# A change to a kernel

A Trainium2 kernel in Tile. Each change is traced through the code before it is run; then its result is given, and at the end why.

## The inputs

The reference program's inputs, by name, type and shape:

~~~text
x: float32 [16, 1024, 256]
adj: int32 [1024, 1024]
L0_gnn_W: float32 [256, 256]
L0_gnn_a: float32 [128]
L1_gnn_W: float32 [256, 256]
L1_gnn_a: float32 [512, 1]
L2_gnn_W: float32 [256, 256]
L2_gnn_a: float32 [4, 128]
L3_gnn_W: float32 [256, 256]
L3_gnn_a: float32 [512, 1]
~~~

## The kernel

This version passes the check below.

~~~python
import math
from contextlib import ExitStack
import concourse.bass as bass
import concourse.tile as tile
from concourse import mybir
from concourse._compat import with_exitstack
from concourse.masks import make_identity
F32 = mybir.dt.float32
BF16 = mybir.dt.bfloat16
I32 = mybir.dt.int32
U8 = mybir.dt.uint8
U16 = mybir.dt.uint16
AF = mybir.ActivationFunctionType
ALU = mybir.AluOpType
AX = mybir.AxisListType
PSUM = bass.MemoryType.PSUM
P = 128
EPS = 1e-5
SHIFT = 60.0
STREAMS = 4
WBUFS = 18
HBUFS = 6
FOUR = (-8, -8, -5, 0, 2, 1, 4, 5, 5, 5, 5, 3, 4.5, 5, 5, 5, 5, 6, 8, 8, 10)
SHORT = (-4, -4, -4, 0, 2, 1, 4, 5, 5, 5, 5, 3, 4.5, 5, 5, 5, 5, 6, 8, 8, 10)
ONE = (2, 2, 2, 3, 4, 3, 5, 7, 7, 7, 7, 4, 7, 8, 8, 8, 8, 8, 11, 11, 12)
SOON = (0, 0, 0, 1, 2, 1, 3, 4, 4, 5, 5, 2, 5, 6, 6, 7, 7, 7, 8, 8, 10)
FIRST = (-4, -4, -4, -2, -0.9, -1, -1, -0.8, -0.8, -0.8, -0.8, 0, 0, 1, 1, 1, 1, 1, 2, 2, 4)
TIGHT = (4, 4, 4, 5, 6, 5, 7, 8, 8, 8, 8, 6, 8, 9, 9, 9, 9, 9, 10, 10, 12)
LATE = (0, 0, 0, 1, 2, 1, 3, 4, 4, 4, 4, 2, 4, 5, 5, 5, 5, 5, 6, 6, 8)
LAYERS = [
    (4, 0.2, 0, 0),
    (1, 0.2, 0, 0),
    (4, 0.2, 128, 1),
    (1, 0.01, 0, 1),
]
@with_exitstack
def kernel_body(ctx: ExitStack, tc: tile.TileContext, x, adj, ws, avs, out):
    nc = tc.nc
    B, N, F = x.shape
    C = N // P
    K = F // P
    HALF = C // 2
    const = ctx.enter_context(tc.tile_pool(name="const", bufs=1))
    ident = const.tile([P, P], F32, name="ident")
    make_identity(nc, ident)
    neghalf = const.tile([P, C], F32, name="neghalf")
    nc.gpsimd.memset(neghalf, -0.5)
    half1 = const.tile([P, 1], F32, name="half1")
    nc.gpsimd.memset(half1, 0.5)
    ones = const.tile([P, P], F32, name="ones")
    nc.gpsimd.memset(ones, 1.0)
    identb = const.tile([P, P], BF16, name="identb")
    masks = [const.tile([P, C, N], U8, name=f"mask{i}") for i in range(2)]
    wx = []
    for l, (H, _, _, _) in enumerate(LAYERS):
        wx.append(const.tile([P, K, F + 2 * H], F32, name=f"wx{l}"))
    nbias = [const.tile([P, 1], F32, name=f"nbias{l}") for l in range(len(LAYERS))]
    rbias = [const.tile([P, 1], F32, name=f"rbias{l}") for l in range(len(LAYERS))]
    cbias = [const.tile([P, 1], F32, name=f"cbias{l}") for l in range(len(LAYERS))]
    shift60 = const.tile([P, 1], F32, name="shift60")
    nc.gpsimd.memset(shift60, SHIFT)
    warm = const.tile([P, 1], F32, name="warm")
    xpool = ctx.enter_context(tc.tile_pool(name="xpool", bufs=STREAMS))
    prep = ctx.enter_context(tc.tile_pool(name="prep", bufs=2))
    small = ctx.enter_context(tc.tile_pool(name="small", bufs=4))
    work = ctx.enter_context(tc.tile_pool(name="work", bufs=2))
    ps_g = ctx.enter_context(tc.tile_pool(name="ps_g", bufs=2, space=PSUM))
    ps = ctx.enter_context(tc.tile_pool(name="ps", bufs=4, space=PSUM))
    dram = ctx.enter_context(tc.tile_pool(name="dram", bufs=4, space=bass.MemoryType.DRAM))
    L = len(LAYERS)
    steps = order_of_steps(B, L)
    xs = {}
    state = [dict() for _ in steps]
    def bank(*shape):
        t = ps.tile([P, 512], F32, name="bank")
        n = math.prod(shape)
        if len(shape) == 1:
            return t[:, 0:n]
        names = "abc"[:len(shape)]
        return t[:, 0:n].rearrange(f"p ({' '.join(names)}) -> p {' '.join(names)}",
                                   **dict(zip(names, shape)))
    def heads_of(t, H):
        return t[..., 0:F + H].rearrange("p c (h d) -> p c h d", h=H)
    def load_weights(l, queue=nc.sync):
        H = LAYERS[l][0]
        for k in range(K):
            queue.dma_start(out=heads_of(wx[l], H)[:, k, :, 0:F // H],
                            in_=ws[l][k * P:(k + 1) * P, :].rearrange("p (h d) -> p h d", h=H))
    def weight_columns(l):
        H, slope, hs, _ = LAYERS[l]
        D = F // H
        st = {}
        def vectors(queue=nc.sync):
            st["a"] = work.tile([P, HALF, H, D], F32, name="w", bufs=WBUFS)
            queue.dma_start(
                out=st["a"][0:1, 2:4],
                in_=bass.AP(tensor=avs[l].tensor, offset=avs[l].offset,
                            ap=[[0, 1], [D, 2], [hs, H], [1, D]]))
        def spread():
            pa = bank(2, H, D)
            nc.tensor.matmul(pa.rearrange("p t h d -> p (t h d)"), lhsT=ones[0:1, :],
                             rhs=st["a"][0:1, 2:4].rearrange("p t h d -> p (t h d)"),
                             start=True, stop=True)
            nc.scalar.activation(st["a"][:, 0:2], pa, AF.Copy)
        def columns(ks=range(K)):
            for k in ks:
                for part in range(2):
                    prod = st["a"][:, 2 + part]
                    wk = heads_of(wx[l], H)[:, k]
                    nc.vector.tensor_mul(prod, wk[:, :, 0:D], st["a"][:, part])
                    nc.vector.tensor_reduce(
                        wk[:, :, D] if part else wx[l][:, k, F + H:F + 2 * H], prod, AX.X, ALU.add)
            if K - 1 not in ks:
                return
            st["sq"] = small.tile([P, K, H], F32, name="sq", bufs=1)
            wd = heads_of(wx[l], H)[:, :, :, D]
            nc.vector.tensor_tensor(st["sq"], wd, wd, op=ALU.mult)
        def bound():
            pn = bank(H)
            for k in range(K):
                nc.tensor.matmul(pn, lhsT=ones, rhs=st["sq"][:, k, :], start=(k == 0),
                                 stop=(k == K - 1))
            top = small.tile([P, 1], F32, name="top", bufs=1)
            nc.vector.tensor_reduce(top, pn, AX.X, ALU.max)
            nc.gpsimd.tensor_tensor(top, top, half1, op=ALU.pow)
            nc.gpsimd.tensor_scalar(cbias[l], top, 16.01, None, op0=ALU.mult)
            nc.gpsimd.tensor_scalar(nbias[l], top, -16.01 * slope, None, op0=ALU.mult)
            nc.gpsimd.tensor_scalar(rbias[l], top, -16.01 * (1.0 - slope), SHIFT,
                                    op0=ALU.mult, op1=ALU.add)
        return vectors, spread, columns, bound
    pairs = {}
    def mask_rows(c):
        st = {}
        def fetch_rows():
            st["raw"] = work.tile([P, N], I32, name="w", bufs=WBUFS)
            nc.sync.dma_start(out=st["raw"], in_=adj.rearrange("(p c) j -> p c j", p=P)[:, c])
        def sign():
            st["sgn"] = work.tile([P, 2, N], BF16, name="w", bufs=WBUFS)
            nc.vector.tensor_scalar(st["sgn"][:, 0], st["raw"], -1.0, 1.0, op0=ALU.max,
                                    op1=ALU.min)
        def turn():
            if c < HALF:
                if c % 2 == 0:
                    pairs[c // 2] = ps_g.tile([P, 2, C, P], BF16, name="g")
                pm = pairs[c // 2][:, c % 2]
            else:
                pm = ps.tile([P, C, P], BF16, name="bank")
            st["pm"] = pm
            sgn = st["sgn"][:, 0].rearrange("p (q c) -> p c q", c=C)
            for jc in range(C):
                nc.tensor.transpose(pm[:, jc, :], sgn[:, jc, :], identb)
        def positive():
            nc.vector.tensor_scalar(masks[0][:, :, c * P:(c + 1) * P], st["pm"], 0.0, None,
                                    op0=ALU.is_gt)
        def nonzero():
            nc.scalar.activation(masks[1][:, :, c * P:(c + 1) * P], st["pm"], AF.Square)
        return fetch_rows, sign, turn, positive, nonzero
    def load(b, parts=1):
        xs[b] = xpool.tile([P, C, F], F32, name="x")
        xb = x[b].rearrange("(p c) f -> p c f", p=P)
        for i in range(parts):
            q = slice(i * C // parts, (i + 1) * C // parts)
            nc.sync.dma_start(out=xs[b][:, q], in_=xb[:, q])
    def preparation(n):
        b, l = steps[n]
        H, slope, _, _ = LAYERS[l]
        D = F // H
        st = state[n]
        def stats(half):
            if half == 0:
                st["bn"] = small.tile([P, C, 6], F32, name="bn")
            bn = st["bn"]
            for c in range(half * HALF, (half + 1) * HALF):
                nc.vector.bn_stats(bn[:, c, :], xs[b][:, c, :])
            q = slice(half * HALF, (half + 1) * HALF)
            if n == 0:
                if half == 1:
                    combine_end(slice(0, HALF), nc.vector)
                combine(q, nc.vector)
            elif H == 1:
                combine(q, nc.gpsimd)
                combine_end(q, nc.gpsimd)
        def combine_all():
            if n == 0:
                combine_end(slice(HALF, C), nc.vector)
            elif H > 1:
                combine(slice(0, C), nc.gpsimd)
                combine_end(slice(0, C), nc.gpsimd)
        def combine(q, engine):
            bn = st["bn"]
            m0, s0, m1, s1 = (bn[:, q, i] for i in (1, 2, 4, 5))
            if q.start == 0:
                st["rstd"] = small.tile([P, C], F32, name="rstd")
                st["shift"] = small.tile([P, C], F32, name="shift")
                st["dev"] = small.tile([P, C], F32, name="dev")
            rstd, shift, dev = (st[i][:, q] for i in ("rstd", "shift", "dev"))
            engine.tensor_tensor(dev, m0, m1, op=ALU.subtract)
            engine.tensor_tensor(dev, dev, dev, op=ALU.mult)
            engine.tensor_scalar(dev, dev, 0.25, EPS, op0=ALU.mult, op1=ALU.add)
            engine.tensor_tensor(rstd, s0, s1, op=ALU.add)
            engine.tensor_scalar(rstd, rstd, 1.0 / F, None, op0=ALU.mult)
            engine.tensor_tensor(rstd, rstd, dev, op=ALU.add)
            nc.gpsimd.tensor_tensor(rstd, rstd, neghalf[:, q], op=ALU.pow)
            engine.tensor_tensor(shift, m0, m1, op=ALU.add)
        def combine_end(q, engine):
            rstd, shift = (st[i][:, q] for i in ("rstd", "shift"))
            engine.tensor_tensor(shift, shift, rstd, op=ALU.mult)
            engine.tensor_scalar(shift, shift, -0.5, None, op0=ALU.mult)
        def normalise(half):
            xn = st["xn", half] = prep.tile([P, K, HALF, P], F32, name="rows", bufs=HBUFS)
            for q in range(HALF):
                c = half * HALF + q
                nc.scalar.activation(xn[:, :, q, :],
                                     xs[b][:, c, :].rearrange("p (k i) -> p k i", k=K), AF.Relu,
                                     bias=st["shift"][:, c:c + 1], scale=st["rstd"][:, c:c + 1])
        def split(half):
            xn = st["xn", half].rearrange("p k q i -> p (k q i)").bitcast(U16)
            bits = prep.tile([P, 2, K * HALF * P], U16, name="rows", bufs=HBUFS)
            nc.scalar.activation(bits, xn.rearrange("p (n s) -> p s n", s=2), AF.Copy)
            st["turned", half] = prep.tile([P, 2, K * HALF, P], U16, name="rows", bufs=HBUFS)
            nc.sync.dma_start_transpose(
                out=st["turned", half].rearrange("p s n i -> p (s n) i"),
                in_=bits.rearrange("p s n -> p (s n)"))
        def merge(half):
            st["hT", half] = prep.tile([P, K, HALF * P], F32, name="rows", bufs=HBUFS)
            nc.scalar.activation(
                st["hT", half].rearrange("p k i -> p (k i)").bitcast(U16).rearrange(
                    "p (n s) -> p n s", s=2),
                st["turned", half].rearrange("p s n i -> p (n i) s"), AF.Copy)
        def transpose(half, k):
            if n > 1:
                (merge if k else split)(half)
                return
            if k == 0:
                st["hT", half] = prep.tile([P, K, HALF * P], F32, name="rows", bufs=HBUFS)
            pt = bank(HALF, P)
            for q in range(HALF):
                nc.tensor.transpose(pt[:, q, :], st["xn", half][:, k, q, :], ident)
            nc.scalar.activation(st["hT", half][:, k, :], pt.rearrange("p q i -> p (q i)"),
                                 AF.Copy)
        def project(c):
            if c == 0:
                st["whx"] = prep.tile([P, C, F + 2 * H], F32, name="whx", bufs=3)
                st["rcol"] = small.tile([P, C, H], F32, name="rcol")
            half, q = divmod(c, HALF)
            pw = bank(F + 2 * H)
            for k in range(K):
                nc.tensor.matmul(pw, lhsT=st["hT", half][:, k, q * P:(q + 1) * P],
                                 rhs=wx[l][:, k, :], start=(k == 0), stop=(k == K - 1))
            nc.scalar.activation(st["whx"][:, c, :], pw, AF.Copy)
            if q < HALF - 1:
                return
            s = slice(half * HALF, (half + 1) * HALF)
            wh = heads_of(st["whx"], H)[:, s]
            nc.scalar.activation(st["rcol"][:, s], wh[:, :, :, D], AF.Exp, bias=rbias[l],
                                 scale=1.0 - slope)
            nc.scalar.activation(wh[:, :, :, D], wh[:, :, :, D], AF.Exp, bias=nbias[l],
                                 scale=slope)
            nc.gpsimd.tensor_tensor(wh[:, :, :, 0:D], wh[:, :, :, 0:D],
                                    wh[:, :, :, D:D + 1].to_broadcast([P, HALF, H, D]),
                                    op=ALU.mult)
        def factors():
            gcol = st["gcol"] = small.tile([P, C, H], F32, name="gcol")
            nc.scalar.activation(gcol, st["whx"][:, :, F + H:F + 2 * H], AF.Relu, bias=cbias[l])
            nc.scalar.activation(gcol, gcol, AF.Exp, bias=shift60, scale=-(1.0 - slope))
        def rows():
            pt = bank(P)[0:C * H]
            nc.tensor.transpose(pt, st["gcol"].rearrange("p c h -> p (c h)"), ident)
            gT = small.tile([C * H, P], F32, name="gT", bufs=2)
            nc.scalar.activation(gT, pt, AF.Copy)
            st["grow"] = dram.tile([H, C, P], F32, name="grow")
            nc.sync.dma_start(out=st["grow"].rearrange("h c i -> c h i"), in_=gT)
        out = [lambda: stats(0), lambda: stats(1), combine_all, lambda: normalise(0), lambda: normalise(1)]
        for half in range(2):
            out += [lambda half=half, k=k: transpose(half, k) for k in range(K)]
            out += [lambda c=c: project(c) for c in range(half * HALF, (half + 1) * HALF)]
        out += [factors, rows, lambda: fetch_heads(n + 1), lambda: None]
        return [(at, piece) for at, piece in zip(agenda_of[n], out, strict=True)]
    def fetch(n, h):
        if n == 0 and h == 0:
            return
        gs = state[n]["gs", h] = work.tile([P, N], F32, name="gs", bufs=2)
        nc.sync.dma_start(out=gs, in_=state[n]["grow"][h].rearrange("c i -> (c i)")
                          .partition_broadcast(P))
    def broadcast(n, h):
        g = state[n]["g", h] = ps_g.tile([P, N], F32, name="g")
        if n == 0 and h == 0:
            for c in range(C):
                nc.tensor.transpose(g[:, c * P:(c + 1) * P],
                                    state[n]["gcol"][:, c, h:h + 1].to_broadcast([P, P]), ident)
            return
        nc.scalar.activation(g, state[n]["gs", h], AF.Copy)
    def weights(n, h, jc):
        w = state[n]["w", h, jc] = work.tile([P, N], F32, name="w", bufs=WBUFS)
        nc.vector.scalar_tensor_tensor(w, state[n]["g", h], state[n]["rcol"][:, jc, h:h + 1],
                                       masks[LAYERS[steps[n][1]][3]][:, jc, :],
                                       op0=ALU.max, op1=ALU.mult)
    def aggregate(n, h, i0, per):
        H = LAYERS[steps[n][1]][0]
        D = F // H
        st = state[n]
        if h == 0 and i0 == 0:
            st["y"] = work.tile([P, C, H, D + 1], F32, name="y")
        acc = bank(per, D + 1)
        cols = P // 2 if H > 1 else P
        for q in range(per):
            for jc in range(C):
                for o in range((i0 + q) * P, (i0 + q + 1) * P, cols):
                    nc.tensor.matmul(acc[o % P:o % P + cols, q, :],
                                     lhsT=st["w", h, jc][:, o:o + cols],
                                     rhs=st["whx"][:, jc, h * (D + 1):(h + 1) * (D + 1)], start=(jc == 0),
                                     stop=(jc == C - 1))
        if n == len(steps) - 1:
            b = steps[n][0]
            y = st["y"][:, i0, 0, 0:D]
            r = small.tile([P, 1], F32, name="rlast")
            nc.vector.reciprocal(r, acc[:, 0, D:D + 1])
            nc.vector.tensor_scalar(y, acc[:, 0, 0:D], r, 0.0, op0=ALU.mult, op1=ALU.max)
            nc.vector.tensor_add(xs[b][:, i0, :], xs[b][:, i0, :], y)
            nc.sync.dma_start(out=out[b].rearrange("(p c) f -> p c f", p=P)[:, i0],
                              in_=xs[b][:, i0, :])
            return
        nc.scalar.activation(st["y"][:, i0:i0 + per, h, :], acc, AF.Copy)
    def slack(n):
        return LAYERS[steps[n + 1][1]][0] == 1
    def finish(n):
        b, l = steps[n]
        H = LAYERS[l][0]
        D = F // H
        st = state[n]
        def views(half):
            s = slice(half * HALF, (half + 1) * HALF)
            return (xs[b][:, s, :].rearrange("p c (h d) -> p (c h) d", h=H),
                    st["y"][:, s, :, 0:D].rearrange("p c h d -> p (c h) d"),
                    st["r"][:, s, :].rearrange("p c h -> p (c h)"))
        def divide():
            st["r"] = small.tile([P, C, H], F32, name="r")
            nc.vector.reciprocal(st["r"], st["y"][:, :, :, D])
        def scaled(half):
            xh, yh, r = views(half)
            rb = r[:, :, None].to_broadcast([P, HALF * H, D])
            if l < L - 1:
                e = st["e", half] = prep.tile([P, HALF * H, D], F32, name="rows",
                                                    bufs=HBUFS)
                if H > 1 and slack(n):
                    nc.vector.scalar_tensor_tensor(e, yh, 0.0, rb, op0=ALU.min, op1=ALU.mult)
            nc.gpsimd.tensor_tensor(yh, yh, rb, op=ALU.mult)
            if l < L - 1 and not (H > 1 and slack(n)):
                nc.gpsimd.tensor_scalar(e, yh, 0.0, -3.0e38, op0=ALU.min, op1=ALU.max)
        def exponential(half):
            if l < L - 1:
                nc.scalar.activation(st["e", half], st["e", half], AF.Exp)
        def add(half):
            xh, yh, r = views(half)
            if l < L - 1:
                e = st["e", half]
                nc.vector.scalar_tensor_tensor(e, e, -1.0, yh, op0=ALU.add, op1=ALU.max)
                nc.gpsimd.tensor_add(xh, xh, e)
                return
            nc.vector.scalar_tensor_tensor(xh, yh, 0.0, xh, op0=ALU.max, op1=ALU.add)
        def store(half):
            nc.sync.dma_start(
                out=out[b].rearrange("(p c) f -> p c f", p=P)[:, half * HALF:(half + 1) * HALF],
                in_=xs[b][:, half * HALF:(half + 1) * HALF, :])
            if half == 1 and b + STREAMS < B:
                load(b + STREAMS)
        at = (0, 0, 0, 0, 1, 1, 1) if slack(n) and H > 1 else (0, 0, 1, 1, 2, 2, 3)
        return list(zip(at, (divide, lambda: scaled(0), lambda: scaled(1), lambda: exponential(0),
                             lambda: exponential(1), lambda: add(0), lambda: add(1)))) + (
                    [(4, lambda: store(0)), (4, lambda: store(1))] if l == L - 1 else [])
    def groups(n):
        if LAYERS[steps[n][1]][0] == 1:
            return [(0, i, 1) for i in range(C)]
        return [(h, i, HALF) for h in range(LAYERS[steps[n][1]][0]) for i in (0, HALF)]
    tiles = [(n, h, jc) for n, (b, l) in enumerate(steps) for h in range(LAYERS[l][0])
             for jc in range(C)]
    place = {t: i for i, t in enumerate(tiles)}
    done = {"tiles": 0, "g": 0, "gs": 0, "rows": 0, "free": 0, "prepared": 0}
    agenda = []
    def prepare(upto):
        while agenda and agenda[0][0] <= upto:
            _, n, piece, last = agenda.pop(0)
            piece()
            if last:
                done["prepared"] = n + 1
    def plan(n):
        new = preparation(n)
        agenda.extend((at, n, piece, i == len(new) - 1) for i, (at, piece) in enumerate(new))
        agenda.sort(key=lambda a: a[:2])
    def fetch_heads(below=0):
        done["rows"] = max(done["rows"], below)
        while done["gs"] < min(done["g"] + 2 * C, len(tiles)):
            n, h, _ = tiles[done["gs"]]
            if n >= done["rows"]:
                break
            fetch(n, h)
            done["gs"] += C
    def emit_heads(i):
        while done["g"] <= min(i + C // 2, done["tiles"] + C, len(tiles) - 1):
            n, h, _ = tiles[done["g"]]
            if n >= done["prepared"]:
                break
            broadcast(n, h)
            done["g"] += C
            fetch_heads()
    def emit_tiles(upto, must=False):
        while done["tiles"] < min(upto, len(tiles)):
            i = done["tiles"]
            if i == done["g"] and tiles[i][0] >= done["prepared"] and must:
                prepare(max(a[0] for a in agenda if a[1] == tiles[i][0]))
            emit_heads(i)
            if i >= done["g"]:
                return
            weights(*tiles[i])
            done["tiles"] += 1
    last, agenda_of = {}, []
    for n, (b, l) in enumerate(steps):
        free = -99
        if b % STREAMS in last:
            over = last[b % STREAMS] + 1
            free = 8 * over + (8 if l == 0 else 2 if LAYERS[steps[over][1]][0] == 1 else 4)
        last[b % STREAMS] = n
        start = 8 * (n - 2)
        kind = ONE if LAYERS[l][0] == 1 else SOON if n < 5 else FOUR
        if kind is FOUR and free > start + kind[0]:
            kind = SHORT
        if kind is ONE and free > start + kind[0]:
            kind = TIGHT
        if free > start + kind[0]:
            kind = LATE
            start = max(free, agenda_of[-1][0] + 5, start - LATE[7])
        agenda_of.append([start + k for k in kind] if n > 1 else FIRST)
        if n > 2:
            assert agenda_of[n][7] >= 8 * (n - 2)
            assert agenda_of[n][3] >= agenda_of[n - 1][12]
    ending = []
    later = {}
    with tc.manual_schedule():
        blocks = [mask_rows(c) for c in range(C)]
        layer = [weight_columns(l) for l in range(L)]
        layer[0][0](nc.scalar)
        load(0, 2)
        load_weights(0)
        for c in range(C):
            blocks[c][0]()
        load(1)
        load_weights(1)
        for i in range(2, STREAMS):
            load(i)
        nc.scalar.activation(warm, half1, AF.Exp)
        nc.vector.tensor_copy(identb, ident)
        layer[0][1]()
        first = [piece for _, piece in preparation(0)]
        order = (
            [first[0], first[1], first[3], lambda: layer[0][2](range(1)), first[2],
             lambda: layer[0][2](range(1, K)), first[5], first[6], first[4], layer[0][3]]
            + [blocks[c][1] for c in range(4)]
            + [first[7], first[8], blocks[0][2], blocks[4][1], blocks[5][1], blocks[0][3],
               first[9], first[10], blocks[1][2], blocks[6][1], blocks[7][1], blocks[1][3],
               first[11], first[12], blocks[2][2], blocks[0][4],
               lambda: prepare(-4), first[13], first[14], blocks[1][4], blocks[2][3],
               blocks[3][2], first[15], first[16], blocks[3][3]]
            + [first[17], blocks[4][2], first[18], first[19], lambda: emit_heads(0),
               blocks[5][2], blocks[6][2], blocks[4][3], blocks[4][4], blocks[5][3], blocks[5][4],
               blocks[6][3], blocks[7][2], blocks[2][4], blocks[3][4], blocks[7][3],
               lambda: prepare(-2), blocks[6][4], lambda: prepare(-1), blocks[7][4]])
        plan(1)
        planned = 2
        done["prepared"] = 1
        for piece in order:
            piece()
        emit_tiles(C, must=True)
        prepare(-0.5)
        for i in range(2, STREAMS):
            load_weights(i)
        for l, at in ((1, 1), (2, 8 * 3 + 3), (3, 8 * 5 + 3)):
            vectors, spread, columns, bound = layer[l]
            later[at] = vectors
            later[at + 1] = lambda spread=spread, columns=columns: (spread(), columns())
            later[at + 8] = bound
        for n in range(len(steps)):
            for k, (h, i0, per) in enumerate(groups(n)):
                while planned < len(steps) and min(
                        a[0] for a in agenda_of[planned:planned + 2]) <= 8 * n + k:
                    plan(planned)
                    planned += 1
                emit_tiles(place[n, h, C - 1] + 1, must=True)
                if i0 + per == C:
                    done["free"] = place[n, h, C - 1] + 1
                upto = min(done["tiles"] + (6 if per > 1 else 3), done["free"] + WBUFS)
                emit_heads(upto - 1 + (0 if per > 1 else C // 2))
                print("AUD", n, k, steps[n], done["tiles"] - place[n, h, 0], done["free"]+WBUFS-done["tiles"], flush=True)
                aggregate(n, h, i0, per)
                while ending and ending[0][0] <= k:
                    ending.pop(0)[1]()
                if 8 * n + k in later:
                    later[8 * n + k]()
                prepare(8 * n + k)
                emit_tiles(upto)
            for _, piece in ending:
                piece()
            ending = finish(n) if n < len(steps) - 1 else []
def order_of_steps(B, L):
    depth = B // STREAMS * L
    one = [[(k // L * STREAMS + s, k % L) for k in range(depth)] for s in range(STREAMS)]
    turns = [0, 1, 2, 0, 3, 1, 2] + [0, 3, 1, 0, 2, 1, 3, 2] * (depth // 2 - 2)
    turns += [0, 3, 1, 0, 2, 3, 1, 2, 3]
    return [one[s].pop(0) for s in turns]
_OUT = ((16, 1024, 256), "float32")
def kernel(**inputs):
    import numpy as np
    import concourse.bacc as bacc
    from concourse.bass_utils import run_bass_kernel_spmd
    nc = bacc.Bacc("TRN2", target_bir_lowering=False, num_devices=1)
    arrays, aps = {}, {}
    for name, a in inputs.items():
        a = np.ascontiguousarray(a)
        arrays[f"in_{name}"] = a
        aps[name] = nc.dram_tensor(f"in_{name}", a.shape, mybir.dt.from_np(a.dtype),
                                   kind="ExternalInput").ap()
    out = nc.dram_tensor("out_0", _OUT[0], mybir.dt.from_np(np.dtype(_OUT[1])),
                         kind="ExternalOutput").ap()
    with tile.TileContext(nc) as tc:
        kernel_body(tc, aps["x"], aps["adj"], [aps[f"L{l}_gnn_W"] for l in range(4)],
                         [aps[f"L{l}_gnn_a"] for l in range(4)], out)
    r = run_bass_kernel_spmd(nc, [arrays], core_ids=[0])
    return r.results[0]["out_0"]
~~~

## The check

Each version is built for the chip and then run in the instruction-level simulator with its race detector on. The run must end, and the outputs must be finite and agree with the reference within bounds. A version can fail by a data race, a semaphore race, a deadlock, NaN or inf, wrong values, a read of memory that it has not written, or a refusal by the build. The simulator fills memory that was never written with NaN and refuses most reads of bytes that still belong to an earlier tile. Tile gives a tile its slot at its first write; tiles of one tag take their slots in the order in which the code first writes them, while other ready work may be reordered; a deadlock over slots is found when the kernel is built.

## Change 1, to the kernel above

~~~diff
--- before.py
+++ after.py
@@ -290,11 +290,20 @@
                                     state[n]["gcol"][:, c, h:h + 1].to_broadcast([P, P]), ident)
             return
         nc.scalar.activation(g, state[n]["gs", h], AF.Copy)
+    def shared(n, h):
+        near = [LAYERS[steps[m][1]][0] for m in (n - 1, n, n + 1) if 0 <= m < len(steps)]
+        if near.count(4) < 2 or LAYERS[steps[n][1]][0] == 1 or (n, h) == (0, 0):
+            return ()
+        return (C // 2 - 1, C - 1) if n == 0 else (C - 1,)
     def weights(n, h, jc):
         w = state[n]["w", h, jc] = work.tile([P, N], F32, name="w", bufs=WBUFS)
-        nc.vector.scalar_tensor_tensor(w, state[n]["g", h], state[n]["rcol"][:, jc, h:h + 1],
-                                       masks[LAYERS[steps[n][1]][3]][:, jc, :],
-                                       op0=ALU.max, op1=ALU.mult)
+        r = state[n]["rcol"][:, jc, h:h + 1]
+        mask = masks[LAYERS[steps[n][1]][3]][:, jc, :]
+        if jc in shared(n, h):
+            nc.gpsimd.tensor_scalar(w, state[n]["gs", h], r, 3.0e38, op0=ALU.max, op1=ALU.min)
+            nc.gpsimd.tensor_tensor(w, w, state[n]["gs", h], op=ALU.mult)
+            return
+        nc.vector.scalar_tensor_tensor(w, state[n]["g", h], r, mask, op0=ALU.max, op1=ALU.mult)
     def aggregate(n, h, i0, per):
         H = LAYERS[steps[n][1]][0]
         D = F // H
@@ -391,7 +400,9 @@
         done["rows"] = max(done["rows"], below)
         while done["gs"] < min(done["g"] + 2 * C, len(tiles)):
             n, h, _ = tiles[done["gs"]]
-            if n >= done["rows"]:
+            back = done["gs"] - 2 * C
+            if n >= done["rows"] or (back >= 0 and shared(*tiles[back][:2])
+                                     and done["tiles"] < back + C):
                 break
             fetch(n, h)
             done["gs"] += C
@@ -413,6 +424,7 @@
                 return
             weights(*tiles[i])
             done["tiles"] += 1
+            fetch_heads()
     last, agenda_of = {}, []
     for n, (b, l) in enumerate(steps):
         free = -99
@@ -489,7 +501,6 @@
                     done["free"] = place[n, h, C - 1] + 1
                 upto = min(done["tiles"] + (6 if per > 1 else 3), done["free"] + WBUFS)
                 emit_heads(upto - 1 + (0 if per > 1 else C // 2))
-                print("AUD", n, k, steps[n], done["tiles"] - place[n, h, 0], done["free"]+WBUFS-done["tiles"], flush=True)
                 aggregate(n, h, i0, per)
                 while ending and ending[0][0] <= k:
                     ending.pop(0)[1]()
~~~

### Trace

1. The diff, hunk by hunk.
- Hunk 1a adds `shared(n, h)`, which returns () or the jc indices (3, 7) or (7,).
- Hunk 1b alters `weights`: for a shared jc, two GpSimd instructions write `w` (tag "w", 18 slots, [128, 1024] F32) from `state[n]["gs", h]` (tag "gs", 2 slots) and `r`. Otherwise the old Vector instruction stays.
- Hunk 2 adds a second break condition to `fetch_heads`, with `back = done["gs"] - 2 * C`.
- Hunk 3 calls `fetch_heads()` after each emitted tile.
- Hunk 4 removes a host `print`, which touches no buffer.

2. Which tiles take the new branch? `turns` begins 0, 1, 2, 0, 3, 1, 2, so steps 0, 1 and 2 are layer 0 (H=4) and step 3 is layer 1 (H=1). For n=0, near = [4, 4], count 2, so heads 1 to 3 return (3, 7); head (0,0) returns (). For n=1, near = [4, 4, 4], giving (7,) for every head. For n=2, near = [4, 4, 1], giving (7,). For n=3, H is 1, giving (). The last step is layer 3 with H=1, giving (). The branch runs many times, beginning at (0, 1, 3).

3. Is `state[n]["gs", h]` present when read? `fetch` returns early only for (0,0), and `shared` excludes that head. Every other head has a DMA that writes all 1024 columns on 128 partitions by `partition_broadcast(P)`. The `broadcast` of that head already reads this tile, and `weights` is emitted only when `i < done["g"]`, thus after that broadcast. The bytes are written before their first read.

4. Can the gs slot be taken over before the late GpSimd read? There are two slots, so the fetch for position p needs one that is free: once p-16 and all before it are released, at most p-8 holds one. Take p = 24, head (0,3): back = 8, head (0,1), shared. The fetch breaks while `done["tiles"] < 16`. It is emitted only after tile 15, which is (0,1,7), the last reader. For a back head that is not shared, the limit `done["g"] + 2 * C` means back < done["g"], so its only reader, the broadcast, is already emitted. For p = 16, back = 0 is (0,0), which is not shared and used no slot. Tile tracks these accesses and makes the release wait for both readers, so neither a race nor a stale read follows.

5. Could the guard starve `broadcast` and give a missing key or a cycle? A broadcast at g = p needs `p <= done["tiles"] + C`, so tiles >= p-8. The guard for p opens exactly at tiles >= p-8. The added `fetch_heads()` after each increment emits the fetch at that point, before the next `emit_heads`. For p = 24: tiles reaches 16, the fetch goes out, then the broadcast may follow. The `done["rows"]` condition is met because, for n >= 1, piece 19 of a preparation calls `fetch_heads(n + 1)` before `done["prepared"]` becomes n+1; for step 0, `first[19]` stands before `emit_heads(0)` in `order`. The key exists every time.

6. Can the new GpSimd work close a loop over "w" slots? A speculative tile is limited by `done["free"] + WBUFS`, and a mandatory one belongs to the current head. The slot freed belongs to a head whose `aggregate` is already emitted, and the whx multiply on GpSimd that those matmuls need comes earlier in GpSimd's queue. The gs DMA behind the read depends on `grow`, written by the Sync queue after factors and rows of that step, also emitted earlier. The waits point backwards, so no cycle appears.

7. Are the operands legal? `gs`, `w` and `rcol` lie in SBUF. GpSimd may not touch PSUM, and the branch reads `gs` instead of the PSUM tile `g`, which respects the Trainium skill's PSUM page. `r` is a [128, 1] F32 slice used as a per-partition scalar. Both operations are elementwise, with output and inputs F32. The second instruction writes w in place over identical partitions, so each Q7 core reads only its own partitions. The read after write of w on the same queue is an access Tile tracks. Buffer counts are unchanged, so no space sum is needed.

8. What values does the new branch compute? The Vector line gives max(g, r) · mask, where mask is 0 or 1 by `is_gt`, or 0 or 1 by the Square of a clipped sign. The new lines are:
`nc.gpsimd.tensor_scalar(w, state[n]["gs", h], r, 3.0e38, op0=ALU.max, op1=ALU.min)`
`nc.gpsimd.tensor_tensor(w, w, state[n]["gs", h], op=ALU.mult)`
The first gives max(gs, r), with the min at 3.0e38 inert. The second multiplies by gs again. `mask` is assigned above and never read here. Is gs perhaps already masked, or a mask under another name? `fetch` fills gs from `grow`, which `rows` writes from `gcol`, the exponential with bias 60. It holds no adjacency. The result is max(g, r) · g with non-edges kept.

9. How large is the error? In `aggregate` the eight jc blocks are summed into one accumulator whose last column is the denominator. Blocks 0 to 6 carry terms of order g, while block 7 carries order g². With gcol = exp(60 - 0.8·relu(s + cbias)), g is typically far from 1. For cbias near 40 it is about e^28, so block 7 outweighs the others by about e^28. Both numerator and denominator are then ruled by the nodes of block 7, without a mask and weighted by g. Attention over the neighbours is replaced by another average. Dividing by the sum does not undo this, because only one block is scaled. All of y for those heads is wrong, and it enters `xs` through `add`.

10. Could it be inf first? The product overflows F32 above about e^88.7. With both factors near e^(60 - 0.8·cbias), that needs 0.8·cbias below roughly 15.7, hence a weight column norm below about 1.2. The input weights are not printed. A shift of 60 suggests that the exponents reach far down, that is, norms of some units, where g is near e^28 and the product near e^56, finite. The later division by a same-sized sum stays finite too. Overflow stays possible with small weights, but is judged less likely.

11. The removed print has no effect on the schedule. The remaining places close.

12. Weighing: slots, guards, keys and legality close in steps 3 to 7. The fault certain on every schedule is the second GpSimd instruction, which multiplies by `gs` where `mask` belongs. The forecast is finite but wrong outputs; overflow to inf from the squared factor is the alternative if the attention norms are small.

Verdict before the run: it gives wrong values (chance of passing: 2 in 100).

### Result

The version produced NaN or inf.

~~~text
NonfiniteError: w_598 has 8192 nonfinite elements, 100%
~~~

## Trying a fix

Steps 8 and 10 found it: multiplying by `gs` squares the factor, and here the product overflows. The message's 8192 elements of `w_598` fit 128 partitions by 64 columns, likely one `lhsT` slice, 100% nonfinite. The second factor must be the unread `mask`.

~~~diff
--- before.py
+++ after.py
@@ -302,5 +302,5 @@
         if jc in shared(n, h):
             nc.gpsimd.tensor_scalar(w, state[n]["gs", h], r, 3.0e38, op0=ALU.max, op1=ALU.min)
-            nc.gpsimd.tensor_tensor(w, w, state[n]["gs", h], op=ALU.mult)
+            nc.gpsimd.tensor_tensor(w, w, mask, op=ALU.mult)
             return
         nc.vector.scalar_tensor_tensor(w, state[n]["g", h], r, mask, op0=ALU.max, op1=ALU.mult)
~~~

The shared tiles now hold max(gs, r) times a mask of 0 or 1, the value the Vector line gives, so nothing is squared. The mask lies in SBUF, and its columns are written before the tiles are emitted. The new risk is a GpSimd instruction with one U8 and one F32 input, which the build might refuse. Slots and guards are unchanged: `gs` still has a late reader, and the fetch guard covers it. A pass is likely. Chance of passing: 91 in 100.

The patched version was refused by the build.

~~~text
DOES NOT COMPILE: (TensorTensor: I-600)Source Kernel "kernel:"File "kernel.py",line 304 [INTERNAL_ERROR] [NCC_IBIR766] Instruction I-600 (TensorTensor) cannot run on engine Pool: the Pool engine does not support a mixed int/float TensorTensor (in0=float32, in1=uint8). This is an instruction-specific engine requirement. Please check if the opcode is allowed to run on this engine with this exact instruction configuration.
[cut]
~~~

### A second try, on top of the first

The first cause stands unrefuted, but its patch fell short: no simulation was reached, as the build refused the new line. The message, cut at its end, names a Pool TensorTensor at line 304, I-600, with in0=float32 and in1=uint8. Those are `w` and `mask`, a slice of the U8 tiles in `masks`; Pool takes no mixed integer and float pair. The Vector line is no TensorTensor and keeps U8. A repair can give Pool the mask as a float. BF16 masks throughout would add 16 KiB per partition; by the printed shapes SBUF holds about 207 KiB of roughly 208 already, so even one whole BF16 row of 2 KiB does not fit. A BF16 strip of 256 columns costs 512 bytes, is filled by a Pool copy and holds 0 and 1 exactly. No other printed Pool TensorTensor mixes kinds.

~~~diff
--- before.py
+++ after.py
@@ -302,5 +302,8 @@
         if jc in shared(n, h):
             nc.gpsimd.tensor_scalar(w, state[n]["gs", h], r, 3.0e38, op0=ALU.max, op1=ALU.min)
-            nc.gpsimd.tensor_tensor(w, w, mask, op=ALU.mult)
+            for o in range(0, N, 2 * P):
+                strip = small.tile([P, 2 * P], BF16, name="strip", bufs=1)
+                nc.gpsimd.tensor_copy(strip, mask[:, o:o + 2 * P])
+                nc.gpsimd.tensor_tensor(w[:, o:o + 2 * P], w[:, o:o + 2 * P], strip, op=ALU.mult)
             return
         nc.vector.scalar_tensor_tensor(w, state[n]["g", h], r, mask, op0=ALU.max, op1=ALU.mult)
~~~

Each product now has F32 and BF16 inputs, both float, and the four strips cover all 1024 columns. The strip's single slot is written and read on Pool alone, so its reuse waits only for an earlier Pool instruction and closes no cycle. The risks are 512 more bytes per partition against a remainder of about 1.3 KB, a refusal of the U8 to BF16 copy or of mixed float widths, and a fault in the schedule that was never reached before. Chance of passing: 84 in 100.

The patched version passed the check.

The pass bears out both causes: the mask as second factor removes the nonfinite values, and a BF16 strip gives Pool operands that the build accepts. The patch cures the fault and keeps the shared tiles on GpSimd, at the price of 512 bytes per partition and eight Pool instructions in place of one product. The SBUF total was counted by hand, no hunk was tested alone, and the patched version was not run on a chip.

## Why change 1 failed

Two rules decide the case. The first is F32 range, applied to the code's formula: `gcol` in layer 0 is exp(60 − 0.8·relu(s + cbias)), so it may reach e^60, while F32 ends near e^88.7. A product that is at least gs² is inf once gs exceeds about e^44.4. The clamp `3.0e38, op0=ALU.max, op1=ALU.min` acts before the second factor and cannot stop this. Before the change, a mask of 0 or 1 could not enlarge a factor.

The second rule comes from the build: Pool takes no TensorTensor of mixed integer and float inputs. The old Vector instruction met no such limit with its U8 mask.

A chip would be harmed by the first fault: the Trainium skill's GPSIMD page says that the ordinary elementwise path computes in fp32, and the lost mask makes results wrong even without overflow. Not run on a chip.

The trace in hindsight. Step 8 found the faulty line, but steps 9, 10 and 12 ranked its consequences wrongly. Step 9 took "For cbias near 40" without any printed weight to support it, then used the resulting e^28 as typical. Step 10 derived nearly the right overflow condition (with s kept it is 0.8·relu(s + cbias) below about 15.6) and judged it less likely because "A shift of 60 suggests" large norms. A shift is only the ceiling of the exponent. The printed `bias=shift60, scale=-(1.0 - slope)` bounds g by e^60, so its square is bounded only by e^120, far above F32's range. Nothing in the printed lines excluded inf, though the norms are not printed.

Step 9 also said "only one block is scaled". For heads 1 to 3 of step 0, `shared` gives (3, 7), so two blocks are.

Step 7 closed legality for F32 operands only. The U8 mask that belonged in the product raised a question of its own, which the build answered in the first try. The slot, guard and key arguments of steps 3 to 6 agree with the pass of the patched version, which keeps those lines.

To carry over. When an elementwise product swaps a 0-or-1 mask for a shifted exponential, bound the new product by the shift (here e^60 squared, e^120) against F32's e^88.7 before choosing between wrong values and inf. Check too that each operand assigned for the new branch is read in it, and that the engine the work moves to accepts that operand's dtype beside the others.
